# Decoder layer with causal attention, long convolution and quantised gated feed-forward

A Trainium2 kernel in raw Bass, and a series of changes to it. Each change is traced through the code, then its result is given.

The kernel runs one decoder layer over 16 sequences, taken as `G = 4` groups of `NB = 4` sequences, `T = 512` tokens per group. Every engine has its own program, and `schedule` gives all but the sync engine one common order: the front stages of group `g` beside the feed-forward tiles of the group before it, with `turn` joining two groups. The first two passes also unpack the quantised feed-forward weights in `NU + 4 = 52` pieces, placed by `START`, the stages named in `with_piece`, and the table `SECOND`. Several float32 operands are divided into a `_hi` and a `_lo` part, so that the tensor engine forms a product from three matmuls in PSUM. All ordering between engines comes from semaphores: `count(eng, sem, per_group, g, k)` waits for `per_group * g + k`, so each such semaphore has to rise by a fixed amount per group.

## The inputs

The reference program's inputs, by name, type and shape:

~~~text
x: float32 [16, 128, 256]
fside_S2_0: float32 [128]
ctx_2048: float32 [16, 128, 256]
L0_attn_wq: float32 [256, 256]
L0_attn_wk: float32 [256, 256]
L0_attn_wv: float32 [256, 256]
L0_attn_wo: float32 [256, 256]
L0_attn_fq1_w: float32 [16, 16]
L0_attn_fq1_b: float32 [16]
L0_attn_fq2_w: float32 [16, 16]
L0_attn_fq2_b: float32 [16]
L0_attn_fk1_w: float32 [16, 16]
L0_attn_fk1_b: float32 [16]
L0_attn_fk2_w: float32 [16, 16]
L0_attn_fk2_b: float32 [16]
L0_attn_norm_w: float32 [16]
L0_xattn_k: float32 [16, 256]
L0_ffn_gate_W_packed: int32 [2048, 128]
L0_ffn_gate_scales: float32 [2048, 8]
L0_ffn_up_W_packed: int32 [2048, 128]
L0_ffn_up_scales: float32 [2048, 8]
L0_ffn_down_W_packed: int32 [256, 1024]
L0_ffn_down_scales: float32 [256, 64]
~~~

## The kernel

This version passes the check below. Parts that the changes do not touch are left out, as marked.

~~~python
import concourse.bass as bass
from concourse import mybir
from contextlib import ExitStack
F32 = mybir.dt.float32
F32R = mybir.dt.float32r
I32 = mybir.dt.int32
ALU = mybir.AluOpType
ACT = mybir.ActivationFunctionType
AX = mybir.AxisListType
P = 128
B, S, D = 16, 128, 256
H, DK = 16, 16
NB = 4
G = B // NB
T = NB * S
KT = D // P
HT = 8
CH, CI = 16, 8
F = 2048
NT = F // P
QC = 256
NQ = F // QC
NTOEP = 4
LN_EPS = 1e-5
RMS_EPS = 1e-5
STEPS = 10
def count(eng, sem, per_group, g, k):
    value = per_group * g + k
    if isinstance(value, int) and value <= 0:
        return
    eng.wait_ge(sem, value)
def nothing(*_):
    pass
def decoder_layer(nc, x, xT, ctx, ctxT, wq, wk, wvT, woT, fT, bias, skip, toep,
# ... lines 35 to 40 left out
    with ExitStack() as stack:
        def sb(name, shape, dt=F32):
            return stack.enter_context(nc.sbuf_tensor(name, shape, dt))
        def sem(name):
            return stack.enter_context(nc.semaphore(name))
# ... lines 46 to 62 left out
        with ExitStack() as early:
            def sbe(name, shape, dt=F32):
                return early.enter_context(nc.sbuf_tensor(name, shape, dt))
# ... lines 66 to 95 left out
        psum = [stack.enter_context(nc.psum_tensor(f"bank{i}", [P, T], F32)) for i in range(8)]
# ... lines 97 to 100 left out
        def sems(*names):
            return [sem(n) for n in names]
# ... lines 103 to 143 left out
        raw_wk = raw_k[:].rearrange("p k (a n) -> p (k a) n", n=D)[:, 0:KT, :]
        def channels(tile, kt, h):
            return tile[:, kt, :].rearrange("p (b c) -> p b c", c=S)[:, :, h * CI:(h + 1) * CI]
        def pairs(tile, i):
            return tile[:, i, :].rearrange("p (k b j i) -> p k b j i", k=KT, b=NB, i=CI)
        units = [(m, c) for c in range(NQ) for m in range(3)]
        NU = 2 * len(units)
        packed = [(gate_p, gate_s), (up_p, up_s), (down_p, down_s)]
        scores = [("score", u) for u in range(17)]
        conv = [("conv", h) for h in range(CH)]
        slots = [[] for _ in range(NT)]
        for n in range(4):
            slots[n] = scores[4 * n:4 * n + 4]
        pause = ("pause", 0)
        slots[4] = [scores[16], ("squares", 0), ("squares", 1)]
        slots[5] = [("sums", 0), ("sums", 1), ("rms", 0)]
        slots[6] = [pause, pause, ("wide", 0)]
        slots[7] = [("factor", 0), pause, pause]
        slots[8] = [("outproj", 0), ("outproj", 1), pause]
        slots[9] = [("norm", 0), pause, ("x1T", 0)]
        slots[10] = [pause, pause, conv[0]]
        for n in range(5):
            slots[11 + n] = conv[3 * n + 1:3 * n + 4]
        def with_piece(name, k):
            return name in ("rms", "factor", "norm") or name == "score" and k % 2 == 1
        SECOND = [(1, 1, 1), (1, 1, 1), (1, 0, 1), (1, 0, 1), (1, 0, 1), (1, 0, 0), (0, 1, 1), (1, 1, 1), (1, 0, 1),
                  (1, 0, 0), (0, 1, 1), (1, 0, 1), (1, 0, 1), (1, 1, 1), (1, 0, 1), (1, 0, 1)]
        START = 3
        FIRST = START + 4 + sum(with_piece(*stage) for slot in slots for stage in slot)
        UNITS_FIRST = FIRST // 2 + 2
        def schedule(eng, turn, front, gate, up, down, unpack):
            pieces = iter(range(NU + 4))
            def beside(times=1):
                for _ in range(times):
                    for n in pieces:
                        unpack(n)
                        break
            def run(g, stages):
                for name, k in stages:
                    if name in front:
                        front[name](g, k)
            def slot(prev, g, s, times=(0, 0, 0)):
                each = -(-len(slots[s]) // 3)
                for i, part in enumerate((gate, up, down)):
                    beside(times[i])
                    part(prev, s)
                    if g is not None:
                        run(g, slots[s][i * each:(i + 1) * each])
            beside(START)
            turn(None, None, 0, lambda pair: beside(1))
            for s in range(NT):
                for stage in slots[s]:
                    run(0, [stage])
                    if with_piece(*stage):
                        beside()
            turn(None, 0, 1, lambda pair: beside(pair // 2))
            for s in range(NT):
                slot(0, 1, s, SECOND[s])
            with eng.Fori(2, G) as g:
                turn(g - 2, g - 1, g)
                for s in range(NT):
                    slot(g - 1, g, s)
            turn(G - 2, G - 1, None)
            for s in range(NT):
                slot(G - 1, None, s)
            turn(G - 1, None, None)
        def spread_waits(eng, g, u):
            mt, hc, b = u // 8, u // 4 % 2, u % 4
            count(eng, qk_ready, 4, g, 2 * mt + 1)
            if u >= 4:
                count(eng, s_mm, 16, g, u - 3)
            elif u < 2:
                count(eng, y_mm, 16, g, 0)
                count(eng, conv_ready, 16, g, 0)
            return mt, hc, b
        block = stack.enter_context(nc.Block())
        @block.sync
        def _(sp):
            def load(g):
                tok, seq = (g * T, g * NB) if isinstance(g, int) else (sp.snap(g * T), sp.snap(g * NB))
                count(sp, v_mm, 2, g, 0)
                sp.dma_start(xT_sb[:], xT_v[:, :, bass.ds(tok, T)]).then_inc(ld_xT, 16)
                if isinstance(g, int):
                    sp.wait_ge(*((z_ready, 16 * g) if g else (fold_mm, 4)))
                else:
                    count(sp, stored, 16, g, -16)
                sp.dma_start(ctxT_sb[:], ctxT_v[:, :, bass.ds(tok, T)]).then_inc(ld_ctxT, 16)
                count(sp, x2_ready, NB, g, 0)
                sp.dma_start(x_sb[:], x_v[:, bass.ds(seq, NB), :]).then_inc(ld_x, 16)
                sp.dma_start(ctx_sb[:], ctx_v[:, bass.ds(seq, NB), :]).then_inc(ld_ctx, 16)
            sp.dma_start(raw_wq, wq.rearrange("(k p) n -> p k n", p=P)).then_inc(ld_fold, 16)
            sp.dma_start(raw_wk, wk.rearrange("(k p) n -> p k n", p=P)).then_inc(ld_fold, 16)
            def fetch(u):
                m, c = units[u]
                codes, scales = packed[m]
                sp.dma_start(raw_w[:, u % 2, :], codes[:, c * QC:(c + 1) * QC]).then_inc(ld_w[u % 2], 16)
                src = scales[:, c * QC:(c + 1) * QC].unsqueeze(1).broadcast_to([HT, P // HT, QC])
                sp.dma_start(raw_s[:, u % 2, :], src).then_inc(ld_w[u % 2], 16)
            fetch(0)
            fetch(1)
            load(0)
            for u in range(2, len(units)):
                if u == UNITS_FIRST:
                    load(1)
                sp.wait_ge(scale_ready, 2 * u - 2)
                fetch(u)
            with sp.Fori(2, G) as g:
                load(g)
            sp.wait_ge(stored, 16 * G)
        @block.gpsimd
        def _(pool):
# ... lines 255 to 262 left out
            pool.wait_ge(filled, 8)
            masks = ((head_one, HT, DK), (skip_mat, CH, CI))
            for tile, n, w in masks:
                nc.gpsimd.affine_select(out=tile[:], in_=tile[:], compare_op=ALU.is_ge, fill=0.0, base=0,
                                        pattern=[[-w, n], [0, w]], channel_multiplier=1).then_inc(pool_mask, 1)
# ... lines 268 to 273 left out
            nc.gpsimd.affine_select(out=causal[:], in_=causal[:], compare_op=ALU.is_ge, fill=0.0,
                                    base=0, pattern=[[1, P]], channel_multiplier=-1).then_inc(const_ready, 1)
            pool.wait_ge(dve_const, 7)
            def unpack(step):
                n = step - 2
# ... lines 279 to 289 left out
                nc.gpsimd.tensor_tensor(weight[:, n % 2], relu6[:, n % 2], sgn_scale[:, n % 3], ALU.mult)\
                    .then_inc(deq_ready, 1)
            def rstd(g, ln):
                count(pool, ve_ready[ln], 2, g, 2)
                nc.gpsimd.tensor_tensor(ve[:, ln, :], ve[:, ln, :], minus_half[:].broadcast_to([P, NB]),
                                        ALU.pow).then_inc(rstd_ready[ln], 1)
            def spread(g, u):
                mt, hc, b = spread_waits(pool, g, u)
                nc.gpsimd.tensor_tensor(qbd[:, u % 4, :].rearrange("p (h c) -> p h c", c=S),
                                        qT_sb[:, mt, b * S:(b + 1) * S].unsqueeze(1).broadcast_to([P, 4, S]),
                                        head_sel[:, 4 * hc:4 * hc + 4].unsqueeze(2).broadcast_to([P, 4, S]),
                                        ALU.mult).then_inc(spread_ready[1], 1)
            def score(g, u):
                if u + 2 < 16 and u % 2:
                    spread(g, u + 2)
            def norm(g, _):
                rstd(g, 0)
            def x1T(g, _):
                products(g, 0)
            def skip_products(g):
                count(pool, x1_ready, NB, g, NB)
                count(pool, ld_ctx, 16, g, 16)
                count(pool, s_mm, 16, g, 16)
                nc.gpsimd.tensor_tensor(prod_sb[:].rearrange("p k t -> p (k t)"),
                                        x_sb[:].rearrange("p b f -> p (b f)"),
                                        ctx_sb[:].rearrange("p b f -> p (b f)"), ALU.mult).then_inc(prod_ready, 1)
            def conv(g, h):
                if h < CH - 1:
                    products(g, h + 1)
                if h == CH - 2:
                    skip_products(g)
            def products(g, h):
                if h == 0:
                    count(pool, ld_ctxT, 16, g, 16)
                    count(pool, s_mm, 16, g, 16)
                if h >= 2:
                    count(pool, y_mm, 16, g, h - 1)
                for kt in range(KT):
                    if h == 0:
                        count(pool, x1T_ready, 2, g, kt + 1)
                    v_i = channels(x1T_sb, kt, h).unsqueeze(2).broadcast_to([P, NB, CI, CI])
                    c_j = channels(ctxT_sb, kt, h).unsqueeze(3).broadcast_to([P, NB, CI, CI])
                    nc.gpsimd.tensor_tensor(pairs(kv_sb, h % 2)[:, kt], v_i, c_j, ALU.mult).then_inc(kv_ready, 1)
            def turn(done, prev, g, beside=nothing):
                if prev is not None:
                    rstd(prev, 1)
                if g is not None:
                    for pair in range(4):
                        beside(pair)
                    spread(g, 1)
                if done is not None:
                    rstd(done, 2)
                    at = done * NB if isinstance(done, int) else pool.snap(done * NB)
                    count(pool, res_ready, NB, done, NB)
                    pool.dma_start(out_v[:, bass.ds(at, NB), :], res_sb).then_inc(stored, 16)
            schedule(pool, turn, {"score": score, "norm": norm, "x1T": x1T, "conv": conv}, nothing, nothing, nothing, unpack)
        @block.scalar
        def _(act):
            act.dma_start(f_small[:], fT.rearrange("n p e -> p n e")).then_inc(ld_small, 16)
            act.dma_start(b_small[:, 0:5], bias).then_inc(ld_small, 16)
            act.dma_start(skip_sb[:], skip).then_inc(ld_small, 16)
            act.dma_start(wv_sb[:], wvT.rearrange("(k p) n -> p k n", p=P)).then_inc(ld_wo, 16)
            act.dma_start(wo_sb[:], woT.rearrange("(k p) n -> p k n", p=P)).then_inc(ld_wo, 16)
            for i in range(4):
                act.wait_ge(fold_mm, i + 1)
                nc.scalar.activation(fold_hi[:, i].rearrange("p k n -> p (k n)"), fb[i][:, :], ACT.Copy)\
                    .then_inc(foldhi_ready, 1)
            act.wait_ge(ld_wo, 32)
            nc.scalar.activation(wv_hi[:], wv_sb[:], ACT.Copy).then_inc(wvhi_ready, 1)
            act.wait_ge(filled, 8)
            act.wait_ge(bd_ready, 1)
            def unpack(step):
                if 1 <= step <= NU:
                    n = step - 1
                    act.wait_ge(code_ready, n + 1)
                    if n >= 2:
                        act.wait_ge(sum6_ready, n - 1)
# ... lines 367 to 373 left out
                if 3 <= step <= NU + 2:
                    q = step - 3
                    act.wait_ge(deq_ready, q + 1)
                    (m, c), w = units[q // 2], q % 2
                    nc.scalar.activation(ffn_hi[:, m, w, c * QC:(c + 1) * QC], weight[:, q % 2], ACT.Copy)\
                        .then_inc(whi_ready, 1)
            def proj(g, p):
                is_q = p % 4 == 0
                count(act, proj_mm, 8, g, p + 1)
                count(act, qk_ready, 4, g, p // 2 - 1)
                if p < 4:
                    count(act, cT_mm, 2, g, 0)
                nc.scalar.activation(gate_q[:, (p // 2) % 2, :], fb[0][:, :], ACT.Identity,
                                     scale=DK ** -0.5 if is_q else 1.0,
                                     bias=b_small[:, 5:6] if is_q else b_small[:, 3:4]).then_inc(q2_ready, 1)
            def vproj(g, j):
                count(act, v_mm, 2, g, j + 1)
                count(act, o_mm, 16, g, 0)
                nc.scalar.activation(
                    v_sb[:, 2 * j:2 * j + 2].rearrange("p b t (w e) -> p (b t) w e", e=DK)[:, :, 0:3:2, :],
                    fb[2 + j][:, :].rearrange("p (n w e) -> p n w e", w=2, e=DK), ACT.Copy).then_inc(v_ready, 1)
            def spread(g, u):
                mt, hc, b = spread_waits(act, g, u)
                for k in range(4):
                    h = 4 * hc + k
                    last = nc.scalar.activation(qbd[:, u % 4, k * P:(k + 1) * P], qT_sb[:, mt, b * S:(b + 1) * S],
                                                ACT.Copy, scale=head_sel[:, h:h + 1])
                last.then_inc(spread_ready[0], 1)
            def score(g, u):
                if u + 2 < 16 and u % 2 == 0:
                    spread(g, u + 2)
            def squares(g, mt):
                count(act, o_mm, 16, g, 8 * mt + 8)
                count(act, spread_ready[0], 8, g, 4 * mt + 4)
                count(act, spread_ready[1], 8, g, 4 * mt + 4)
                nc.scalar.activation(rms_sb[:, mt, :], fb[2 + mt][:, :], ACT.Square).then_inc(sq_ready, 1)
            def wide(g, _):
                count(act, ms_mm, 2, g, 2)
                count(act, rms_ready, 1, g, 1)
                nc.scalar.activation(rms_sb[:].rearrange("p k (n e) -> p (k n) e", e=DK),
                                     inv_rms[:].unsqueeze(2).broadcast_to([P, NB * H, DK]), ACT.Copy)\
                    .then_inc(wide_ready, 1)
            def factor(g, _):
                for mt in range(KT):
                    count(act, rT_mm, 2, g, mt + 1)
                    nc.scalar.activation(fac_sb[:, mt, :], fb[mt][:, :], ACT.Copy).then_inc(rT_ready, 1)
            def x1T(g, _):
                for j in range(KT):
                    count(act, x1T_mm, 2, g, j + 1)
                    nc.scalar.activation(x1T_sb[:, j, :], fb[2 + j][:, :], ACT.Copy).then_inc(x1T_ready, 1)
            def load_filter(g, h):
                if h < NTOEP - 1:
                    count(act, y_mm, 16, g, 0)
                else:
                    count(act, y_mm, 16, g, h - NTOEP + 1)
                act.dma_start(toep_sb[:, h % NTOEP, :], toep[h]).then_inc(ld_toep[h % NTOEP], 16)
            def conv(g, h):
                if h + NTOEP - 1 < CH:
                    load_filter(g, h + NTOEP - 1)
            def norm(g, _):
                for h in range(NTOEP - 1):
                    load_filter(g, h)
            def turn(done, prev, g, beside=nothing):
                if g is not None:
                    for kt in range(KT):
                        count(act, ld_xT, 16, g, 16)
                        nc.scalar.activation(xT_hi[:, kt, :], xT_sb[:, kt, :], ACT.Copy)\
                            .then_inc(xhi_ready, 1)
                    for p in range(0, 8, 2):
                        proj(g, p)
                        beside(p // 2)
                    spread(g, 0)
                    vproj(g, 0)
                if prev is not None:
                    for w in range(2):
                        count(act, x2T_mm, 2, prev, w + 1)
                        nc.scalar.activation(x2T_hi[:, w, :], x2T_ps[w][:, :], ACT.Copy).then_inc(x2hi_ready, 1)
                if g is not None:
                    vproj(g, 1)
            def gelu(g, n):
                count(act, gate_mm, NT, g, n + 1)
                if n >= 2:
                    count(act, down_mm, NT, g, n - 1)
                nc.scalar.activation(inter[:, n % 2, :], gate_ps[:, :], ACT.Gelu_apprx_tanh).then_inc(gelu_ready, 1)
            def inner_hi(g, n):
                count(act, inter_ready, NT, g, n + 1)
                if n >= 2:
                    count(act, down_mm, NT, g, n - 1)
                nc.scalar.activation(inter_hi[:, n % 2, :], inter[:, n % 2, :], ACT.Copy).then_inc(ihi_ready, 1)
            schedule(act, turn, {"score": score, "squares": squares, "wide": wide, "factor": factor, "x1T": x1T,
                                 "norm": norm, "conv": conv},
                     gelu, inner_hi, nothing, unpack)
        @block.vector
        def _(dve):
            dve.wait_ge(ld_small, 48)
            dve.wait_ge(const_ready, 4)
            for i in range(4):
                nc.vector.tensor_tensor(f_bd[:, i, :].rearrange("p (h e) -> p h e", e=DK), head_one[:],
                                        f_small[:, i, :].unsqueeze(1).broadcast_to([P, HT, DK]), ALU.mult)\
                    .then_inc(dve_const, 1)
            nc.vector.tensor_copy(head_sel[:], head_one[:, :, 0]).then_inc(dve_const, 1)
            nc.vector.tensor_scalar(skip_mat[:], skip_mat[:], skip_sb[:, 0:1], None, ALU.mult).then_inc(dve_const, 1)
            nc.vector.tensor_scalar(b_small[:, 5:6], b_small[:, 1:2], DK ** -0.5, None, ALU.mult).then_inc(bd_ready, 1)
            for i in range(4):
                dve.wait_ge(foldhi_ready, i + 1)
                nc.vector.tensor_tensor(fold_lo[:, i].rearrange("p k n -> p (k n)"), fb[i][:, :],
                                        fold_hi[:, i].rearrange("p k n -> p (k n)").bitcast(F32), ALU.subtract)\
                    .then_inc(foldlo_ready, 1)
            dve.wait_ge(ld_wo, 32)
            nc.vector.tensor_scalar(wo_sb[:], wo_sb[:], b_small[:, 4:5], None, ALU.mult).then_inc(dve_const, 1)
            dve.wait_ge(wvhi_ready, 1)
            nc.vector.tensor_tensor(wv_lo[:], wv_sb[:], wv_hi[:].bitcast(F32), ALU.subtract)\
                .then_inc(wvlo_ready, 1)
            dve.wait_ge(dve_const, 7)
            def unpack(n):
                if 2 <= n <= NU + 1:
                    q = n - 2
                    dve.wait_ge(relu_ready, 2 * q + 1)
                    nc.vector.scalar_tensor_tensor(relu4[:, q % 2], code[:, q % 3], -0.125, relu4[:, q % 2],
                                                   ALU.mult, ALU.subtract).then_inc(sum4_ready, 1)
                if n >= 4:
                    q = n - 4
                    (m, c), w = units[q // 2], q % 2
                    dve.wait_ge(whi_ready, q + 1)
                    nc.vector.tensor_tensor(ffn_lo[:, m, w, c * QC:(c + 1) * QC], weight[:, q % 2],
                                            ffn_hi[:, m, w, c * QC:(c + 1) * QC].bitcast(F32), ALU.subtract)\
                        .then_inc(wlo_ready, 1)
                if n < NU:
# ... lines 502 to 511 left out
                    nc.vector.scalar_tensor_tensor(sgn_scale[:, n % 3], sgn_scale[:, n % 3].bitcast(I32), 4.0, raw_s[:, u % 2],
                                                   ALU.subtract, ALU.mult).then_inc(scale_ready, 1)
            def proj(g, p):
                mt, is_q = p // 4, p % 4 == 1
                count(dve, proj_mm, 8, g, p + 1)
                count(dve, q2_ready, 4, g, p // 2 + 1)
                if is_q:
                    count(dve, on_ready, 2, g, 0)
                else:
                    count(dve, skip_mm, 2, g, 0)
                nc.vector.scalar_tensor_tensor((qT_sb if is_q else kT_sb)[:, mt, :], fb[1][:, :],
                                               b_small[:, 0:1] if is_q else b_small[:, 2:3],
                                               gate_q[:, (p // 2) % 2, :], ALU.add, ALU.mult).then_inc(qk_ready, 1)
            def score(g, u):
                if u == 16:
                    return
                count(dve, s_mm, 16, g, u + 1)
                count(dve, o_mm, 16, g, u - 1)
                nc.vector.tensor_tensor(sc_sb[:, u % 2], fb[u % 2][:, :].rearrange("p (h c) -> p h c", c=P),
                                        causal[:].unsqueeze(1).broadcast_to([P, 4, P]), ALU.mult).then_inc(sm_ready, 1)
            def rms(g, _):
                count(dve, ms_mm, 2, g, 2)
# ... lines 534 to 541 left out
                nc.vector.tensor_scalar(inv_rms[:].bitcast(I32), newton[:].bitcast(I32), -1, 0x5f3759df,
                                        ALU.mult, ALU.add).then_inc(newton_step, 1)
                for i in range(3):
                    count(dve, newton_step, STEPS, g, 3 * i + 2)
                    nc.vector.tensor_tensor(newton[:], inv_rms[:], inv_rms[:], ALU.mult).then_inc(newton_step, 1)
                    count(dve, newton_step, STEPS, g, 3 * i + 3)
                    nc.vector.scalar_tensor_tensor(newton[:], newton[:], -0.5, mean_sq[:], ALU.mult, ALU.mult)\
                        .then_inc(newton_step, 1)
                    count(dve, newton_step, STEPS, g, 3 * i + 4)
                    nc.vector.scalar_tensor_tensor(inv_rms[:], newton[:], 1.5, inv_rms[:], ALU.add, ALU.mult)\
                        .then_inc(rms_ready if i == 2 else newton_step, 1)
            def factor(g, _):
                count(dve, o_mm, 16, g, 16)
                for mt in range(KT):
                    count(dve, rT_ready, 2, g, mt + 1)
                    nc.vector.tensor_tensor(o_sb[:, mt, :], fb[2 + mt][:, :], fac_sb[:, mt, :], ALU.mult)\
                        .then_inc(on_ready, 1)
            def stats(g, ln, tile, j):
                for b in (2 * j, 2 * j + 1):
                    if b == 2:
                        count(dve, st_ready[ln], NB, g, 2)
                    nc.vector.bn_stats(st[:, ln, b, :], tile[:, b, :]).then_inc(st_ready[ln], 1)
                if j == 0:
                    return
                for b in (0, 1):
                    nc.vector.bn_aggr(mv[:, ln, b, :], st[:, ln, b, :]).then_inc(mv_ready[ln], 1)
                count(dve, st_ready[ln], NB, g, 4)
                count(dve, mv_ready[ln], NB, g, 2)
                nc.vector.tensor_scalar(ve[:, ln, 0:2], mv[:, ln, 0:2, 1], LN_EPS, None, ALU.add).then_inc(ve_ready[ln], 1)
                for b in (2, 3):
                    nc.vector.bn_aggr(mv[:, ln, b, :], st[:, ln, b, :]).then_inc(mv_ready[ln], 1)
            def normalise(g, ln, tile, into):
                count(dve, mv_ready[ln], NB, g, NB)
                nc.vector.tensor_scalar(ve[:, ln, 2:4], mv[:, ln, 2:4, 1], LN_EPS, None, ALU.add).then_inc(ve_ready[ln], 1)
                count(dve, rstd_ready[ln], 1, g, 1)
                for b in range(NB):
                    nc.vector.tensor_scalar(into[:, b, :], tile[:, b, :], mv[:, ln, b, 0:1], ve[:, ln, b:b + 1],
                                            ALU.subtract, ALU.mult).then_inc(ln_ready[ln], 1)
            def outproj(g, j):
                count(dve, wo_mm, 2, g, j + 1)
                count(dve, ld_x, 16, g, 16)
                both = x_sb[:, 2 * j:2 * j + 2].rearrange("p b f -> p (b f)")
                nc.vector.tensor_tensor(both, fb[j][:, :], both, ALU.add).then_inc(y_ready[0], 1)
                count(dve, y_ready[0], 2, g, j + 1)
                stats(g, 0, x_sb, j)
            def norm(g, _):
                normalise(g, 0, x_sb, x_sb)
            def conv(g, h):
                if h:
                    conv_sum(g, h - 1)
            def conv_sum(g, h):
                count(dve, y_mm, 16, g, h + 1)
                count(dve, ld_ctxT, 16, g, 16)
                if h >= 2:
                    count(dve, conv_ready, 16, g, h - 1)
                for lt in range(KT):
                    c_i = channels(ctxT_sb, lt, h).unsqueeze(2).broadcast_to([P, NB, CI, CI])
                    last = nc.vector.tensor_tensor(pairs(z_sb, h % 2)[:, lt],
                                                   fb[h % 2][:, :].rearrange("p (k b j i) -> p k b j i", k=KT, b=NB, i=CI)[:, lt],
                                                   c_i, ALU.mult)
                last.then_inc(z_ready, 1)
                count(dve, z_ready, 16, g, h + 1)
                nc.vector.tensor_reduce(conv_sb[:, :, :, h * CI:(h + 1) * CI], pairs(z_sb, h % 2), AX.X, ALU.add)\
                    .then_inc(conv_ready, 1)
            def x2_half(g, j):
                both = x_sb[:, 2 * j:2 * j + 2].rearrange("p b f -> p (b f)")
                ctx2 = ctx_sb[:, 2 * j:2 * j + 2].rearrange("p b f -> p (b f)")
                count(dve, skip_mm, 2, g, j + 1)
                nc.vector.tensor_tensor(ctx2, skip_ps[j][:, :], ctx2, ALU.mult).then_inc(sk_ready, 1)
                count(dve, cT_mm, 2, g, j + 1)
                nc.vector.tensor_tensor(both, fb[2 + j][:, :], both, ALU.add).then_inc(half_ready, 1)
                count(dve, half_ready, 2, g, j + 1)
                count(dve, sk_ready, 2, g, j + 1)
                nc.vector.tensor_tensor(both, both, ctx2, ALU.add).then_inc(y_ready[1], 1)
                count(dve, y_ready[1], 2, g, j + 1)
                stats(g, 1, x_sb, j)
            def total(done, prev):
                if prev is None:
                    dve.wait_ge(stored, 16 * done)
                count(dve, down_mm, NT, done, NT)
                for j in range(2):
                    nc.vector.tensor_tensor(res_sb[:, 2 * j:2 * j + 2].rearrange("p b f -> p (b f)"), down_ps[j][:, :],
                                            x2_sb[:, 2 * j:2 * j + 2].rearrange("p b f -> p (b f)"), ALU.add)\
                        .then_inc(y_ready[2], 1)
            def turn(done, prev, g, beside=nothing):
                if prev is not None:
                    conv_sum(prev, CH - 1)
                if g is not None:
                    for kt in range(KT):
                        count(dve, xhi_ready, 2, g, kt + 1)
                        nc.vector.tensor_tensor(xT_lo[:, kt, :], xT_sb[:, kt, :],
                                                xT_hi[:, kt, :].bitcast(F32), ALU.subtract).then_inc(xlo_ready, 1)
                if done is not None:
                    total(done, prev)
                if prev is not None:
                    x2_half(prev, 0)
                if g is not None:
                    proj(g, 1)
                    beside(0)
                if prev is not None:
                    x2_half(prev, 1)
                if g is not None:
                    proj(g, 3)
                    beside(1)
                if prev is not None:
                    if done is not None:
                        count(dve, y_ready[2], 2, done, 2)
                    normalise(prev, 1, x_sb, x2_sb)
                if g is not None:
                    proj(g, 5)
                    beside(2)
                    proj(g, 7)
                    beside(3)
                if done is not None:
                    count(dve, y_ready[2], 2, done, 2)
                    stats(done, 2, res_sb, 0)
                    stats(done, 2, res_sb, 1)
                if prev is not None:
                    for w in range(2):
                        count(dve, x2hi_ready, 2, prev, w + 1)
                        nc.vector.tensor_tensor(x2T_lo[:, w, :], x2T_ps[w][:, :], x2T_hi[:, w, :].bitcast(F32),
                                                ALU.subtract).then_inc(x2lo_ready, 1)
                if done is not None:
                    normalise(done, 2, res_sb, res_sb)
            def split(g, n):
                count(dve, ihi_ready, NT, g, n + 1)
                if n >= 2:
                    count(dve, down_mm, NT, g, n - 1)
                nc.vector.tensor_tensor(inter_lo[:, n % 2, :], inter[:, n % 2, :], inter_hi[:, n % 2, :].bitcast(F32),
                                        ALU.subtract).then_inc(ilo_ready, 1)
            def inner(g, n):
                count(dve, up_mm, NT, g, n + 1)
                count(dve, gelu_ready, NT, g, n + 1)
                nc.vector.tensor_tensor(inter[:, n % 2, :], up_ps[:, :], inter[:, n % 2, :], ALU.mult).then_inc(inter_ready, 1)
            schedule(dve, turn, {"score": score, "rms": rms, "factor": factor, "outproj": outproj, "norm": norm,
                                 "conv": conv}, nothing, inner, split, unpack)
        @block.tensor
        def _(pe):
            pe.wait_ge(ld_fold, 32)
            pe.wait_ge(dve_const, 4)
            for i in range(4):
                raw = raw_wq if i < 2 else raw_wk
# ... lines 684 to 688 left out
                last.then_inc(fold_mm, 1)
            pe.wait_ge(ld_wo, 32)
            pe.wait_ge(dve_const, 7)
            def split_mm(ps, w_hi, w_lo, x_hi, x_lo, start, stop):
                nc.tensor.matmul(ps, w_hi, x_lo, start=start, stop=False, skip_group_check=True)
                nc.tensor.matmul(ps, w_lo, x_hi, start=False, stop=False, skip_group_check=True)
                return nc.tensor.matmul(ps, w_hi, x_hi, start=False, stop=stop, skip_group_check=True)
            def proj(g, p):
                mt, is_k, first = p // 4, p % 4 // 2, p % 2
                if p == 0:
                    count(pe, z_ready, 16, g, 0)
                if isinstance(g, int) and g == 0:
                    pe.wait_ge(foldlo_ready, 2 if p < 2 else 4)
                if first:
                    count(pe, qk_ready, 4, g, p // 2)
                else:
                    count(pe, q2_ready, 4, g, p // 2)
                i = 2 * is_k + (0 if first else 1)
                cols = slice(mt * P, (mt + 1) * P)
                for kt in range(KT):
                    if p == 0:
                        count(pe, xlo_ready, 2, g, kt + 1)
                    last = split_mm(fb[first][:, :], fold_hi[:, i, kt, cols], fold_lo[:, i, kt, cols],
                                    xT_hi[:, kt, :], xT_lo[:, kt, :], kt == 0, kt == KT - 1)
                last.then_inc(proj_mm, 1)
            def vproj(g, j):
                if j == 0:
                    count(pe, half_ready, 2, g, 0)
                    if isinstance(g, int) and g == 0:
                        pe.wait_ge(wvlo_ready, 1)
                for b in (2 * j, 2 * j + 1):
                    for kt in range(KT):
                        toks = slice(b * S, (b + 1) * S)
                        last = split_mm(fb[2 + j][:, (b % 2) * D:(b % 2 + 1) * D], xT_hi[:, kt, toks],
                                        xT_lo[:, kt, toks], wv_hi[:, kt, :], wv_lo[:, kt, :],
                                        kt == 0, kt == KT - 1)
                last.then_inc(v_mm, 1)
            def score(g, u):
                if u < 16:
# ... lines 728 to 748 left out
            def sums(g, mt):
                count(pe, sm_ready, 16, g, 16)
                count(pe, sq_ready, 2, g, mt + 1)
                for b in range(NB):
                    at = b * H + mt * HT
                    last = nc.tensor.matmul(fb[0][:, at:at + HT], rms_sb[:, mt, b * S:(b + 1) * S], head_sel[:],
                                            start=True, stop=True)
                last.then_inc(ms_mm, 1)
            def factor(g, _):
                count(pe, wide_ready, 1, g, 1)
                wide = rms_sb[:].rearrange("p k t -> p (k t)")
                for mt in range(KT):
                    for b in range(NB):
                        at = b * D + mt * P
                        last = nc.tensor.transpose(fb[mt][:, b * S:(b + 1) * S], wide[:, at:at + P], ident[:])
                    last.then_inc(rT_mm, 1)
            def outproj(g, j):
                count(pe, on_ready, 2, g, 2)
                for b in (2 * j, 2 * j + 1):
                    for kt in range(KT):
                        last = nc.tensor.matmul(fb[j][:, (b % 2) * D:(b % 2 + 1) * D],
                                                o_sb[:, kt, b * S:(b + 1) * S], wo_sb[:, kt, :],
                                                start=kt == 0, stop=kt == KT - 1)
                last.then_inc(wo_mm, 1)
            def x1T(g, _):
                for b in range(NB):
                    count(pe, x1_ready, NB, g, b + 1)
                    for j in range(KT):
                        last = nc.tensor.transpose(fb[2 + j][:, b * S:(b + 1) * S], x_sb[:, b, j * P:(j + 1) * P],
                                                   ident[:])
                        if b == NB - 1:
                            last.then_inc(x1T_mm, 1)
            def conv(g, h):
                count(pe, ld_toep[h % NTOEP], 16 * CH // NTOEP, g, 16 * (h // NTOEP + 1))
                count(pe, kv_ready, 32, g, 2 * h + 1)
                if h >= 2:
                    count(pe, z_ready, 16, g, h - 1)
                n = NB * CI * CI
                diag, off = toep_sb[:, h % NTOEP, 0:P], toep_sb[:, h % NTOEP, P:2 * P]
                kv = kv_sb[:, h % 2, :]
                nc.tensor.matmul(fb[h % 2][:, 0:n], diag, kv[:, 0:n], start=True, stop=True)
                nc.tensor.matmul(fb[h % 2][:, n:2 * n], off, kv[:, 0:n], start=True, stop=False)
                count(pe, kv_ready, 32, g, 2 * h + 2)
                nc.tensor.matmul(fb[h % 2][:, n:2 * n], diag, kv[:, n:2 * n], start=False, stop=True).then_inc(y_mm, 1)
            def conv_out(g):
                count(pe, prod_ready, 1, g, 1)
                for j in range(2):
                    nc.tensor.matmul(skip_ps[j][:, :], skip_mat[:].rearrange("p h i -> p (h i)"), prod_sb[:, j, :],
                                     start=True, stop=True).then_inc(skip_mm, 1)
                count(pe, conv_ready, 16, g, 16)
                for j in range(2):
                    for b in (2 * j, 2 * j + 1):
                        for lt in range(KT):
                            at = (b % 2) * D + lt * P
                            last = nc.tensor.transpose(fb[2 + j][:, at:at + P], conv_sb[:, lt, b, :], ident[:])
                    last.then_inc(cT_mm, 1)
            def x2T(g):
                count(pe, sk_ready, 2, g, 2)
                for b in range(NB):
                    count(pe, x2_ready, NB, g, b + 1)
                    for w in range(2):
                        last = nc.tensor.transpose(x2T_ps[w][:, b * S:(b + 1) * S], x2_sb[:, b, w::2], ident[:])
                        if b == NB - 1:
                            last.then_inc(x2T_mm, 1)
            def turn(done, prev, g, beside=nothing):
                if done is not None:
                    down(done, NT - 1)
                if prev is not None:
                    conv_out(prev)
                if g is not None:
                    for p in range(8):
                        proj(g, p)
                    vproj(g, 0)
                if prev is not None:
                    x2T(prev)
                if g is not None:
                    vproj(g, 1)
            def weights_ready(g, n, m):
                if isinstance(g, int) and g == 0 and n % 2 == 0:
                    pe.wait_ge(wlo_ready, 2 * (3 * (n // 2) + m))
# ... lines 829 to 852 left out
            def gate(g, n):
                times_x2(g, n, 0, gate_ps, gelu_ready, gate_mm)
            def up(g, n):
                times_x2(g, n, 1, up_ps, inter_ready, up_mm)
            def down_before(g, n):
                if n:
                    down(g, n - 1)
            schedule(pe, turn, {"score": score, "sums": sums, "factor": factor, "outproj": outproj, "x1T": x1T,
                                "conv": conv}, gate, up, down_before, nothing)
def kernel(**inputs):
# ... lines 863 to 870 left out
    def by_input(packed):
        t = packed.reshape(NT // 2, P, 2, -1).transpose(3, 0, 2, 1)
        return t.reshape(t.shape[0], -1)
    def down_rows(packed):
        t = packed.T.reshape(NT // 2, -1, D).transpose(1, 0, 2)
        return t.reshape(t.shape[0], -1)
    arrays = {
# ... lines 878 to 885 left out
        "fT": np.stack([np.tile(a[f"attn_{n}_w"].T, (heads, 1)) for n in ("fq1", "fq2", "fk1", "fk2")]),
        "bias": np.stack([np.tile(a[n], heads) for n in ("attn_fq1_b", "attn_fq2_b", "attn_fk1_b", "attn_fk2_b",
# ... lines 888 to 899 left out
    aps = {n: nc.dram_tensor(f"in_{n}", v.shape, mybir.dt.from_np(v.dtype), kind="ExternalInput").ap()
           for n, v in arrays.items()}
    out = nc.dram_tensor("out_0", (B, S, D), F32, kind="ExternalOutput").ap()
# ... lines 903 to 906 left out
~~~

## The check

Each version is built for the chip and then run in the instruction-level simulator with its race detector on. The run must end, and the outputs must be finite and agree with the reference within bounds. A version can fail by a data race (a PSUM bank conflict among them), a semaphore race, a deadlock, NaN or inf, wrong values, a read of memory that it has not written, or a refusal by the build. The simulator fills memory that was never written with NaN and refuses most reads of bytes that still belong to an earlier tile.

## Change 1, to the kernel above

~~~diff
--- before.py
+++ after.py
@@ -167,8 +167,8 @@
         def with_piece(name, k):
             return name in ("rms", "factor", "norm") or name == "score" and k % 2 == 1
         SECOND = [(1, 1, 1), (1, 1, 1), (1, 0, 1), (1, 0, 1), (1, 0, 1), (1, 0, 0), (0, 1, 1), (1, 1, 1), (1, 0, 1),
-                  (1, 0, 0), (0, 1, 1), (1, 0, 1), (1, 0, 1), (1, 1, 1), (1, 0, 1), (1, 0, 1)]
-        START = 3
+                  (1, 0, 1), (0, 1, 1), (1, 1, 1), (1, 0, 1), (1, 1, 1), (1, 0, 1), (1, 0, 1)]
+        START = 1
         FIRST = START + 4 + sum(with_piece(*stage) for slot in slots for stage in slot)
         UNITS_FIRST = FIRST // 2 + 2
         def schedule(eng, turn, front, gate, up, down, unpack):
@@ -219,10 +219,13 @@
         block = stack.enter_context(nc.Block())
         @block.sync
         def _(sp):
+            def load_xT(g, tok):
+                count(sp, v_mm, 2, g, 0)
+                sp.dma_start(xT_sb[:], xT_v[:, :, bass.ds(tok, T)]).then_inc(ld_xT, 16)
             def load(g):
                 tok, seq = (g * T, g * NB) if isinstance(g, int) else (sp.snap(g * T), sp.snap(g * NB))
-                count(sp, v_mm, 2, g, 0)
-                sp.dma_start(xT_sb[:], xT_v[:, :, bass.ds(tok, T)]).then_inc(ld_xT, 16)
+                if not isinstance(g, int) or g:
+                    load_xT(g, tok)
                 if isinstance(g, int):
                     sp.wait_ge(*((z_ready, 16 * g) if g else (fold_mm, 4)))
                 else:
@@ -233,6 +236,7 @@
                 sp.dma_start(ctx_sb[:], ctx_v[:, bass.ds(seq, NB), :]).then_inc(ld_ctx, 16)
             sp.dma_start(raw_wq, wq.rearrange("(k p) n -> p k n", p=P)).then_inc(ld_fold, 16)
             sp.dma_start(raw_wk, wk.rearrange("(k p) n -> p k n", p=P)).then_inc(ld_fold, 16)
+            load_xT(0, 0)
             def fetch(u):
                 m, c = units[u]
                 codes, scales = packed[m]
@@ -345,12 +349,19 @@
             schedule(pool, turn, {"score": score, "norm": norm, "x1T": x1T, "conv": conv}, nothing, nothing, nothing, unpack)
         @block.scalar
         def _(act):
+            def split_x(g):
+                for kt in range(KT):
+                    count(act, ld_xT, 16, g, 16)
+                    nc.scalar.activation(xT_hi[:, kt, :], xT_sb[:, kt, :], ACT.Copy)\
+                        .then_inc(xhi_ready, 1)
             act.dma_start(f_small[:], fT.rearrange("n p e -> p n e")).then_inc(ld_small, 16)
             act.dma_start(b_small[:, 0:5], bias).then_inc(ld_small, 16)
             act.dma_start(skip_sb[:], skip).then_inc(ld_small, 16)
             act.dma_start(wv_sb[:], wvT.rearrange("(k p) n -> p k n", p=P)).then_inc(ld_wo, 16)
             act.dma_start(wo_sb[:], woT.rearrange("(k p) n -> p k n", p=P)).then_inc(ld_wo, 16)
             for i in range(4):
+                if i == 2:
+                    split_x(0)
                 act.wait_ge(fold_mm, i + 1)
                 nc.scalar.activation(fold_hi[:, i].rearrange("p k n -> p (k n)"), fb[i][:, :], ACT.Copy)\
                     .then_inc(foldhi_ready, 1)
@@ -435,10 +446,8 @@
                     load_filter(g, h)
             def turn(done, prev, g, beside=nothing):
                 if g is not None:
-                    for kt in range(KT):
-                        count(act, ld_xT, 16, g, 16)
-                        nc.scalar.activation(xT_hi[:, kt, :], xT_sb[:, kt, :], ACT.Copy)\
-                            .then_inc(xhi_ready, 1)
+                    if not isinstance(g, int) or g:
+                        split_x(g)
                     for p in range(0, 8, 2):
                         proj(g, p)
                         beside(p // 2)
@@ -465,6 +474,11 @@
                      gelu, inner_hi, nothing, unpack)
         @block.vector
         def _(dve):
+            def split_x(g):
+                for kt in range(KT):
+                    count(dve, xhi_ready, 2, g, kt + 1)
+                    nc.vector.tensor_tensor(xT_lo[:, kt, :], xT_sb[:, kt, :],
+                                            xT_hi[:, kt, :].bitcast(F32), ALU.subtract).then_inc(xlo_ready, 1)
             dve.wait_ge(ld_small, 48)
             dve.wait_ge(const_ready, 4)
             for i in range(4):
@@ -474,13 +488,15 @@
             nc.vector.tensor_copy(head_sel[:], head_one[:, :, 0]).then_inc(dve_const, 1)
             nc.vector.tensor_scalar(skip_mat[:], skip_mat[:], skip_sb[:, 0:1], None, ALU.mult).then_inc(dve_const, 1)
             nc.vector.tensor_scalar(b_small[:, 5:6], b_small[:, 1:2], DK ** -0.5, None, ALU.mult).then_inc(bd_ready, 1)
+            dve.wait_ge(ld_wo, 32)
+            nc.vector.tensor_scalar(wo_sb[:], wo_sb[:], b_small[:, 4:5], None, ALU.mult).then_inc(dve_const, 1)
             for i in range(4):
+                if i == 2:
+                    split_x(0)
                 dve.wait_ge(foldhi_ready, i + 1)
                 nc.vector.tensor_tensor(fold_lo[:, i].rearrange("p k n -> p (k n)"), fb[i][:, :],
                                         fold_hi[:, i].rearrange("p k n -> p (k n)").bitcast(F32), ALU.subtract)\
                     .then_inc(foldlo_ready, 1)
-            dve.wait_ge(ld_wo, 32)
-            nc.vector.tensor_scalar(wo_sb[:], wo_sb[:], b_small[:, 4:5], None, ALU.mult).then_inc(dve_const, 1)
             dve.wait_ge(wvhi_ready, 1)
             nc.vector.tensor_tensor(wv_lo[:], wv_sb[:], wv_hi[:].bitcast(F32), ALU.subtract)\
                 .then_inc(wvlo_ready, 1)
@@ -627,10 +643,8 @@
                 if prev is not None:
                     conv_sum(prev, CH - 1)
                 if g is not None:
-                    for kt in range(KT):
-                        count(dve, xhi_ready, 2, g, kt + 1)
-                        nc.vector.tensor_tensor(xT_lo[:, kt, :], xT_sb[:, kt, :],
-                                                xT_hi[:, kt, :].bitcast(F32), ALU.subtract).then_inc(xlo_ready, 1)
+                    if not isinstance(g, int) or g:
+                        split_x(g)
                 if done is not None:
                     total(done, prev)
                 if prev is not None:
~~~

The change issues group 0's `xT_sb` load before the first `fetch`, moves that group's `xT_hi` and `xT_lo` split into the weight fold, scales `wo_sb` earlier, and adjusts `START` and `SECOND`. Two things are to be checked: whether `xhi_ready` and `xlo_ready` rise exactly `KT` times for every group, and whether all `NU + 4` `unpack` pieces are issued, each before the wait needing it.

`schedule` calls `turn` for group 0, for group 1, and in `eng.Fori(2, G)`. The guard `if not isinstance(g, int) or g:` is false only for the integer 0, and `split_x(0)` runs once at `i == 2` of each fold loop. Both semaphores therefore rise by `KT = 2` per group, as `count(dve, xhi_ready, 2, g, kt + 1)` and `count(pe, xlo_ready, 2, g, kt + 1)` expect. The `ld_xT` wait is met because no wait precedes `load_xT(0, 0)`.

`START` gives 1 piece, the first `turn` 4 and the first slots 11, so `FIRST` is 16. The second `turn` gives 2 and `SECOND` 36: 54 calls for 52 pieces. `fetch(9)`, the last before `load(1)`, needs `scale_ready` at 16, which those 16 pieces supply.

Vector piece `n` raises `wlo_ready` to n - 3. The tightest tile is 14: its `up` unit is 22, ending at q = 45, the fiftieth piece. 51 calls precede `inner(0, 14)` and its `up_mm` wait. The 52nd and last piece stands in slot 14, before `split(0, 14)`, and `down(0, 14)` comes in slot 15.

Verdict: it passes the check.

Result: the version passed the check.

## Change 2, on top of change 1

~~~diff
--- before.py
+++ after.py
@@ -586,9 +586,9 @@
                 nc.vector.tensor_scalar(ve[:, ln, 0:2], mv[:, ln, 0:2, 1], LN_EPS, None, ALU.add).then_inc(ve_ready[ln], 1)
                 for b in (2, 3):
                     nc.vector.bn_aggr(mv[:, ln, b, :], st[:, ln, b, :]).then_inc(mv_ready[ln], 1)
-            def normalise(g, ln, tile, into):
                 count(dve, mv_ready[ln], NB, g, NB)
                 nc.vector.tensor_scalar(ve[:, ln, 2:4], mv[:, ln, 2:4, 1], LN_EPS, None, ALU.add).then_inc(ve_ready[ln], 1)
+            def normalise(g, ln, tile, into):
                 count(dve, rstd_ready[ln], 1, g, 1)
                 for b in range(NB):
                     nc.vector.tensor_scalar(into[:, b, :], tile[:, b, :], mv[:, ln, b, 0:1], ve[:, ln, b:b + 1],
@@ -604,8 +604,10 @@
                 normalise(g, 0, x_sb, x_sb)
             def conv(g, h):
                 if h:
-                    conv_sum(g, h - 1)
-            def conv_sum(g, h):
+                    conv_times(g, h - 1)
+                if h >= 2:
+                    conv_sum(g, h - 2)
+            def conv_times(g, h):
                 count(dve, y_mm, 16, g, h + 1)
                 count(dve, ld_ctxT, 16, g, 16)
                 if h >= 2:
@@ -616,6 +618,7 @@
                                                    fb[h % 2][:, :].rearrange("p (k b j i) -> p k b j i", k=KT, b=NB, i=CI)[:, lt],
                                                    c_i, ALU.mult)
                 last.then_inc(z_ready, 1)
+            def conv_sum(g, h):
                 count(dve, z_ready, 16, g, h + 1)
                 nc.vector.tensor_reduce(conv_sb[:, :, :, h * CI:(h + 1) * CI], pairs(z_sb, h % 2), AX.X, ALU.add)\
                     .then_inc(conv_ready, 1)
@@ -626,6 +629,9 @@
                 nc.vector.tensor_tensor(ctx2, skip_ps[j][:, :], ctx2, ALU.mult).then_inc(sk_ready, 1)
                 count(dve, cT_mm, 2, g, j + 1)
                 nc.vector.tensor_tensor(both, fb[2 + j][:, :], both, ALU.add).then_inc(half_ready, 1)
+            def x2_rest(g, j):
+                both = x_sb[:, 2 * j:2 * j + 2].rearrange("p b f -> p (b f)")
+                ctx2 = ctx_sb[:, 2 * j:2 * j + 2].rearrange("p b f -> p (b f)")
                 count(dve, half_ready, 2, g, j + 1)
                 count(dve, sk_ready, 2, g, j + 1)
                 nc.vector.tensor_tensor(both, both, ctx2, ALU.add).then_inc(y_ready[1], 1)
@@ -641,6 +647,8 @@
                         .then_inc(y_ready[2], 1)
             def turn(done, prev, g, beside=nothing):
                 if prev is not None:
+                    conv_times(prev, CH - 1)
+                    conv_sum(prev, CH - 2)
                     conv_sum(prev, CH - 1)
                 if g is not None:
                     if not isinstance(g, int) or g:
@@ -649,6 +657,7 @@
                     total(done, prev)
                 if prev is not None:
                     x2_half(prev, 0)
+                    x2_rest(prev, 0)
                 if g is not None:
                     proj(g, 1)
                     beside(0)
@@ -658,12 +667,15 @@
                     proj(g, 3)
                     beside(1)
                 if prev is not None:
+                    x2_rest(prev, 1)
+                if g is not None:
+                    proj(g, 5)
+                    beside(2)
+                if prev is not None:
                     if done is not None:
                         count(dve, y_ready[2], 2, done, 2)
                     normalise(prev, 1, x_sb, x2_sb)
                 if g is not None:
-                    proj(g, 5)
-                    beside(2)
                     proj(g, 7)
                     beside(3)
                 if done is not None:
~~~

The change moves the second `ve` write into `stats`, runs `conv_sum` one step behind a new `conv_times`, splits `x2_rest` from `x2_half`, and places `proj(g, 5)` before `normalise`. Two things are to be checked: whether each `z_sb` half is reduced before `conv_times` overwrites it, with every `h` handled once, and whether the new order in `turn` leaves no circular wait through `ve_ready` and `rstd_ready`.

`conv` issues products 0 to 14 and sums 0 to 13; the next `turn` adds product 15 and sums 14 and 15, so each `h` is handled once. From `h` = 2, product `h` writes half `h % 2` after `count(dve, conv_ready, 16, g, h - 1)`, which covers sum h - 2, that half's last reader; that sum stands one `conv` call earlier in the queue. Sum `h` waits for `z_ready` at 16g + h + 1. The next group's products 0 and 1 follow `x2_half`, whose `cT_mm` wait comes behind the tensor engine's `count(pe, conv_ready, 16, g, 16)`.

Both `ve_ready` increments now stand in `stats`, and `x2_rest(prev, 1)` reaches them before `proj(g, 5)`. The pool's `turn` begins with `rstd(prev, 1)`, needing exactly those two.

`proj(g, 5)` needs `proj_mm` and `q2_ready`; its `on_ready` count comes from the vector engine's own earlier `factor`. The tensor engine issues all eight `proj` before `x2T(prev)`, the reader of `x2_sb`. In the second `turn`, `beside(2)` is piece 16, whose `whi_ready` wait of 13 is raised by scalar step 15, already issued. `normalise` then waits only on the pool, so no circle closes.

Verdict: it passes the check.

Result: the version passed the check.

## Change 3, on top of change 2

~~~diff
--- before.py
+++ after.py
@@ -446,8 +446,10 @@
                     load_filter(g, h)
             def turn(done, prev, g, beside=nothing):
                 if g is not None:
-                    if not isinstance(g, int) or g:
-                        split_x(g)
+                    for kt in range(KT):
+                        count(act, ld_xT, 16, g, 16)
+                        nc.scalar.activation(xT_hi[:, kt, :], xT_sb[:, kt, :], ACT.Copy)\
+                            .then_inc(xhi_ready, 1)
                     for p in range(0, 8, 2):
                         proj(g, p)
                         beside(p // 2)
@@ -604,10 +606,8 @@
                 normalise(g, 0, x_sb, x_sb)
             def conv(g, h):
                 if h:
-                    conv_times(g, h - 1)
-                if h >= 2:
-                    conv_sum(g, h - 2)
-            def conv_times(g, h):
+                    conv_sum(g, h - 1)
+            def conv_sum(g, h):
                 count(dve, y_mm, 16, g, h + 1)
                 count(dve, ld_ctxT, 16, g, 16)
                 if h >= 2:
@@ -618,7 +618,6 @@
                                                    fb[h % 2][:, :].rearrange("p (k b j i) -> p k b j i", k=KT, b=NB, i=CI)[:, lt],
                                                    c_i, ALU.mult)
                 last.then_inc(z_ready, 1)
-            def conv_sum(g, h):
                 count(dve, z_ready, 16, g, h + 1)
                 nc.vector.tensor_reduce(conv_sb[:, :, :, h * CI:(h + 1) * CI], pairs(z_sb, h % 2), AX.X, ALU.add)\
                     .then_inc(conv_ready, 1)
@@ -647,8 +646,6 @@
                         .then_inc(y_ready[2], 1)
             def turn(done, prev, g, beside=nothing):
                 if prev is not None:
-                    conv_times(prev, CH - 1)
-                    conv_sum(prev, CH - 2)
                     conv_sum(prev, CH - 1)
                 if g is not None:
                     if not isinstance(g, int) or g:
~~~

The change merges `conv_times` back into `conv_sum` and, in the scalar engine's `turn`, replaces the guarded `split_x(g)` call with an inline `xT_hi` loop. Two things are to be checked: whether `conv_sum` runs once for every `h` with its `z_sb` accesses ordered, and whether `xhi_ready` rises exactly `KT` times per group so that its waits cover every write of `xT_hi`.

`conv` calls `conv_sum` for indices 0 to 14 and `turn` for 15. Products wait for `conv_ready` at 16g + h - 1 from `h` = 2, and each `tensor_reduce` waits for `z_ready` at 16g + h + 1. Both halves of `z_sb` stay ordered, so this place holds.

On the scalar engine `split_x(0)` still stands at `if i == 2:` of the fold loop, and the inlined loop has no guard. Group 0 is copied twice, raising `xhi_ready` to 4 instead of 2. The vector engine's `split_x(0)` starts at `xhi_ready` 1, reads `xT_sb` and `xT_hi`, and writes `xT_lo`.

Before its second copy the scalar engine waits on `fold_mm`, `ld_wo`, `filled`, `bd_ready` and `ld_xT`. Only `bd_ready` is raised by the vector engine, on the `b_small` scaling ahead of its fold loop. The second read of `xT_sb` and rewrite of `xT_hi` are therefore unordered against that subtraction, its write of `xT_lo` included: a data race in group 0's `turn`. Group 1's waits for `xhi_ready` at 3 and 4 would also be met too early, but that comes later.

Verdict: it fails with a data race.

Result: the version failed with a data race.

~~~text
RaceCondition: Single-core race (core 0)
READ(xT_sb) without proper synchronization with prior op WRITE(xT_lo) which is DVE instruction #11, but this READ is only synchronized with DVE instructions through #7.
Prior Instruction I-2024 : DVE TensorTensor wait:S[xhi_ready]>=1 out=[dt.float32r@xT_lo_set:[[1024, 128], [1, 512]]] in=[dt.float32@xT_sb_set:[[1024, 128], [1, 512]], dt.float32@xT_hi_set:[[1024, 128], [1, 512]]] op=AluOpType.subtract  update:S[xlo_ready]++1
Current Instruction I-921 : ACT Activation wait:S[ld_xT]>=16 out=[dt.float32r@xT_hi_set:[[1024, 128], [1, 512]]] in=[dt.float32@xT_sb_set:[[1024, 128], [1, 512]], 0, 1, 0] func=ActivationFunctionType.Copy  update:S[xhi_ready]++1
~~~

## Change 4, on top of change 1

~~~diff
--- before.py
+++ after.py
@@ -219,13 +219,10 @@
         block = stack.enter_context(nc.Block())
         @block.sync
         def _(sp):
-            def load_xT(g, tok):
+            def load(g):
+                tok, seq = (g * T, g * NB) if isinstance(g, int) else (sp.snap(g * T), sp.snap(g * NB))
                 count(sp, v_mm, 2, g, 0)
                 sp.dma_start(xT_sb[:], xT_v[:, :, bass.ds(tok, T)]).then_inc(ld_xT, 16)
-            def load(g):
-                tok, seq = (g * T, g * NB) if isinstance(g, int) else (sp.snap(g * T), sp.snap(g * NB))
-                if not isinstance(g, int) or g:
-                    load_xT(g, tok)
                 if isinstance(g, int):
                     sp.wait_ge(*((z_ready, 16 * g) if g else (fold_mm, 4)))
                 else:
@@ -236,7 +233,6 @@
                 sp.dma_start(ctx_sb[:], ctx_v[:, bass.ds(seq, NB), :]).then_inc(ld_ctx, 16)
             sp.dma_start(raw_wq, wq.rearrange("(k p) n -> p k n", p=P)).then_inc(ld_fold, 16)
             sp.dma_start(raw_wk, wk.rearrange("(k p) n -> p k n", p=P)).then_inc(ld_fold, 16)
-            load_xT(0, 0)
             def fetch(u):
                 m, c = units[u]
                 codes, scales = packed[m]
@@ -586,9 +582,9 @@
                 nc.vector.tensor_scalar(ve[:, ln, 0:2], mv[:, ln, 0:2, 1], LN_EPS, None, ALU.add).then_inc(ve_ready[ln], 1)
                 for b in (2, 3):
                     nc.vector.bn_aggr(mv[:, ln, b, :], st[:, ln, b, :]).then_inc(mv_ready[ln], 1)
-            def normalise(g, ln, tile, into):
                 count(dve, mv_ready[ln], NB, g, NB)
                 nc.vector.tensor_scalar(ve[:, ln, 2:4], mv[:, ln, 2:4, 1], LN_EPS, None, ALU.add).then_inc(ve_ready[ln], 1)
+            def normalise(g, ln, tile, into):
                 count(dve, rstd_ready[ln], 1, g, 1)
                 for b in range(NB):
                     nc.vector.tensor_scalar(into[:, b, :], tile[:, b, :], mv[:, ln, b, 0:1], ve[:, ln, b:b + 1],
@@ -626,6 +622,9 @@
                 nc.vector.tensor_tensor(ctx2, skip_ps[j][:, :], ctx2, ALU.mult).then_inc(sk_ready, 1)
                 count(dve, cT_mm, 2, g, j + 1)
                 nc.vector.tensor_tensor(both, fb[2 + j][:, :], both, ALU.add).then_inc(half_ready, 1)
+            def x2_rest(g, j):
+                both = x_sb[:, 2 * j:2 * j + 2].rearrange("p b f -> p (b f)")
+                ctx2 = ctx_sb[:, 2 * j:2 * j + 2].rearrange("p b f -> p (b f)")
                 count(dve, half_ready, 2, g, j + 1)
                 count(dve, sk_ready, 2, g, j + 1)
                 nc.vector.tensor_tensor(both, both, ctx2, ALU.add).then_inc(y_ready[1], 1)
@@ -649,6 +648,7 @@
                     total(done, prev)
                 if prev is not None:
                     x2_half(prev, 0)
+                    x2_rest(prev, 0)
                 if g is not None:
                     proj(g, 1)
                     beside(0)
@@ -658,12 +658,15 @@
                     proj(g, 3)
                     beside(1)
                 if prev is not None:
+                    x2_rest(prev, 1)
+                if g is not None:
+                    proj(g, 5)
+                    beside(2)
+                if prev is not None:
                     if done is not None:
                         count(dve, y_ready[2], 2, done, 2)
                     normalise(prev, 1, x_sb, x2_sb)
                 if g is not None:
-                    proj(g, 5)
-                    beside(2)
                     proj(g, 7)
                     beside(3)
                 if done is not None:
~~~

The change returns group 0's `xT_sb` load to `load`, after the first two `fetch` calls, moves the second `ve` write into `stats`, splits `x2_rest` from `x2_half`, and places `proj(g, 5)` before `normalise`. Two things are to be checked: whether `split_x(0)` receives `ld_xT` without a circular wait through `fold_mm`, and whether `ve_ready` and `rstd_ready` still order every access to `ve`.

`load(0)` follows `fetch(0)` and `fetch(1)`, neither of which waits, and its `count` on `v_mm` returns for a value of 0. The `xT_sb` load is thus issued before the sync engine waits for `fold_mm` at 4. `split_x(0)` waits for `ld_xT` at 16; the Trainium skill's page "DMA: Bandwidth & Descriptors" says that the full 16 means all data has landed. The vector engine takes `xhi_ready` 1 and 2 between `foldhi_ready` 2 and 3, matching the scalar engine's order, so no circle runs through `fold_mm`.

`stats` at `j` = 1 writes `ve[:, ln, 0:2]` after `mv_ready` reaches 4g + 2 and `ve[:, ln, 2:4]` after 4g + 4, raising `ve_ready[ln]` twice. The pool's `rstd` rewrites all four columns after 2g + 2 and raises `rstd_ready[ln]`, for which `normalise` waits before reading.

In `turn`, `x2_rest(prev, 1)` issues both writes before `proj(g, 5)`, and `rstd(prev, 1)` opens the pool's `turn`. Before the next group's `ve` writes the vector engine waits for work of other engines that itself waited for the `ln_ready` increments on those reads.

Verdict: it passes the check.

Result: the version passed the check.

## Change 5, on top of change 4

~~~diff
--- before.py
+++ after.py
@@ -167,8 +167,8 @@
         def with_piece(name, k):
             return name in ("rms", "factor", "norm") or name == "score" and k % 2 == 1
         SECOND = [(1, 1, 1), (1, 1, 1), (1, 0, 1), (1, 0, 1), (1, 0, 1), (1, 0, 0), (0, 1, 1), (1, 1, 1), (1, 0, 1),
-                  (1, 0, 1), (0, 1, 1), (1, 1, 1), (1, 0, 1), (1, 1, 1), (1, 0, 1), (1, 0, 1)]
-        START = 1
+                  (1, 0, 0), (0, 1, 1), (1, 0, 1), (1, 0, 1), (1, 1, 1), (1, 0, 1), (1, 0, 1)]
+        START = 3
         FIRST = START + 4 + sum(with_piece(*stage) for slot in slots for stage in slot)
         UNITS_FIRST = FIRST // 2 + 2
         def schedule(eng, turn, front, gate, up, down, unpack):
@@ -219,10 +219,13 @@
         block = stack.enter_context(nc.Block())
         @block.sync
         def _(sp):
+            def load_xT(g, tok):
+                count(sp, v_mm, 2, g, 0)
+                sp.dma_start(xT_sb[:], xT_v[:, :, bass.ds(tok, T)]).then_inc(ld_xT, 16)
             def load(g):
                 tok, seq = (g * T, g * NB) if isinstance(g, int) else (sp.snap(g * T), sp.snap(g * NB))
-                count(sp, v_mm, 2, g, 0)
-                sp.dma_start(xT_sb[:], xT_v[:, :, bass.ds(tok, T)]).then_inc(ld_xT, 16)
+                if not isinstance(g, int) or g:
+                    load_xT(g, tok)
                 if isinstance(g, int):
                     sp.wait_ge(*((z_ready, 16 * g) if g else (fold_mm, 4)))
                 else:
@@ -233,6 +236,7 @@
                 sp.dma_start(ctx_sb[:], ctx_v[:, bass.ds(seq, NB), :]).then_inc(ld_ctx, 16)
             sp.dma_start(raw_wq, wq.rearrange("(k p) n -> p k n", p=P)).then_inc(ld_fold, 16)
             sp.dma_start(raw_wk, wk.rearrange("(k p) n -> p k n", p=P)).then_inc(ld_fold, 16)
+            load_xT(0, 0)
             def fetch(u):
                 m, c = units[u]
                 codes, scales = packed[m]
~~~

The change restores `START = 3` and the earlier `SECOND` table, and issues group 0's `xT_sb` load through `load_xT` before the first `fetch`. Two things are to be checked: whether `START`, `SECOND` and `UNITS_FIRST` still issue every `unpack` piece and `fetch` before the wait that needs it, and whether `xT_sb` is loaded exactly once per group, with `ld_xT` rising by 16.

`START` gives 3 pieces, the first `turn` 4 and the first slots 11, so `FIRST` is 18 and `UNITS_FIRST` is 11. `fetch(10)`, the last before `load(1)`, waits for `scale_ready` at 18, which those pieces supply. The second `turn` adds pieces 18 and 19, both of unit 9, already fetched. `SECOND` sums to 34, so 54 calls cover 52 pieces.

Vector piece `n` raises `wlo_ready` to n - 3. For tile 14, `gate` uses unit 21 and needs 48 pieces; `up` uses unit 22 and needs 50. 51 calls precede `inner(0, 14)` and its `up_mm` wait. The 52nd and last piece stands in slot 14, before `split(0, 14)`; `down(0, 14)`, which needs unit 23, comes in slot 15.

`load_xT(0, 0)` is issued once, and `if not isinstance(g, int) or g:` skips only the integer 0 inside `load`. Groups 1, 2 and 3 pass through it once each, so `ld_xT` rises by 16 per group, matching `count(act, ld_xT, 16, g, 16)`. Each reload waits for `v_mm` at 2g, after the tensor engine's last use of the previous split.

Verdict: it passes the check.

Result: the version passed the check.
